# A change to a kernel

A Trainium2 kernel in raw Bass. Each change is traced through the code before it is run; then its result is given, and at the end why.

## The inputs

From the reference program:

~~~python
kernel_name = 'mk_gnn_resnorm_d4_gnn_r16_d8a6ab'
~~~

The reference program's inputs, by name, type and shape:

~~~text
x: float32 [6250, 128]
src: int32 [206250]
dst: int32 [206250]
edge_attr_50: float32 [206250, 50]
edge_type_16: int32 [206250]
edge_weight: float32 [206250]
node_type_8: int32 [6250]
L0_gnn_W: float32 [128, 128]
L0_gnn_att_src: float32 [4, 32]
L0_gnn_att_dst: float32 [4, 32]
L0_gnn_gat_bias: float32 [128]
L0_gnn_skip_W: float32 [128, 128]
L0_gnn_skip_b: float32 [128]
L0_gnn_ln_g: float32 [128]
L0_gnn_ln_b: float32 [128]
L1_gnn_Wlin: float32 [128, 128]
L1_gnn_blin: float32 [128]
L1_gnn_gamma: float32 [128]
L1_gnn_beta: float32 [128]
L1_gnn_Wg: float32 [128, 128]
L1_gnn_bg: float32 [128]
L2_gnn_type_emb: float32 [8, 128]
L2_gnn_Wk: float32 [256, 128]
L2_gnn_Wq: float32 [256, 128]
L2_gnn_Wv: float32 [256, 128]
L2_gnn_rel_scale: float32 [16, 8]
L2_gnn_Wo: float32 [128, 128]
L2_gnn_bo: float32 [128]
L2_gnn_Wskip: float32 [256, 128]
L2_gnn_gamma: float32 [128]
L2_gnn_beta: float32 [128]
L3_gnn_mlp_w1: float32 [128, 50]
L3_gnn_mlp_b1: float32 [128]
L3_gnn_mlp_w2: float32 [128, 128]
L3_gnn_mlp_b2: float32 [128]
L3_gnn_lin1_w: float32 [128, 128]
L3_gnn_lin2_w: float32 [128, 128]
L3_gnn_lin2_b: float32 [128]
L3_gnn_lin_w: float32 [128, 128]
L3_gnn_lin_b: float32 [128]
~~~

## The kernel

This version passes the check below. Parts that the changes do not touch are left out, as marked.

~~~python
from contextlib import ExitStack
import numpy as np
import concourse.bass as bass
from concourse import mybir
F32 = mybir.dt.float32
BF16 = mybir.dt.bfloat16
I32 = mybir.dt.int32
U32 = mybir.dt.uint32
ALU = mybir.AluOpType
ACT = mybir.ActivationFunctionType
AX = mybir.AxisListType
P = 128
N = 6250
E = 206250
KT = 4
SLOTS = 4
ROUND = KT * SLOTS
NR = -(-E // (P * ROUND))
T = NR * ROUND
EP = T * P
# ... lines 21 to 28 left out
NT = NP // P
HALF = ROUND // 2
RW = ROUND * P
PAIRS = NR // 2
RELQ = -(-NR // 4)
RELP = -(-NR // 2)
# ... lines 35 to 41 left out
TP = -(-T // P)
# ... lines 43 to 49 left out
BIG = 1e30
LN_EPS, BN_EPS, SM_EPS = 1e-5, 1e-5, 1e-16
LN2 = float(np.log(2.0))
SP_CAP = 20.0
TW = 5660
PACE, LAG = 62, 60
class Steps:
    def __init__(self, engine, sem, base=0):
        self.engine, self.sem, self.base, self.n = engine, sem, base, 0
    def mark(self, ins):
        ins.then_inc(self.sem, 1)
        self.n += 1
    def settle(self):
        self.engine.wait_ge(self.sem, self.base + self.n)
    def link(self, ins):
        self.mark(ins)
        self.settle()
class Arena:
    def __init__(self, tensor, lo, hi):
        self.t, self.at, self.hi = tensor, lo, hi
    def take(self, *dims, parts=P, dtype=F32):
        n = int(np.prod(dims))
        words = n if dtype in (F32, I32, U32) else -(-n // 2)
        v = self.t[0:parts, self.at:self.at + words]
        self.at += words
        assert self.at <= self.hi, (self.at, self.hi)
        if dtype != F32:
            v = v.bitcast(dtype)
        names = "abcd"[:len(dims)]
        if len(dims) == 1:
            return v
        return v.rearrange(f"p ({' '.join(names)}) -> p {' '.join(names)}", **dict(zip(names, dims)))
def over(ap, *shape):
    while len(ap.shape) < len(shape):
        ap = ap.unsqueeze(len(ap.shape))
    return ap.to_broadcast(list(shape))
def build(nc, a, out):
    ctx = ExitStack()
    with ctx:
# ... lines 89 to 95 left out
        def met(engine, i=None):
# ... lines 97 to 114 left out
        rel_d = scratch("relation_rows", (P, (T + ROUND) * H2))
# ... lines 116 to 119 left out
        AC = sb("AC", [P, T * 2 * H0])
        PM = sb("PM", [P, T * H2])
        TMP = sb("TMP", [P, TW])
        lr = sb("lr", [P, T])
        src_idx = sb("src_idx", [P, T], U32)
        first_i = sb("first_i", [1, T], I32)
        narrow_i = sb("narrow_i", [1, 1], I32)
        iota_f = sb("iota_f", [P, P])
# ... lines 128 to 145 left out
        PS = [ctx.enter_context(nc.psum_tensor(f"ps{i}", [P, 2, 512], F32)) for i in range(4)]
# ... lines 147 to 157 left out
        def table_rows(d, c, width):
            return d[bass.ds(c * CN, CN), 0:width].rearrange("(t p) f -> p t f", p=P)
        def row_bc(name, n=P, parts=P):
            return a[name].partition_broadcast(parts)
        def col_in(name):
            return a[name].rearrange("(f o) -> f o", o=1)
        ld_w, ld_bounds, ld_marks, ld_rows, ld_prev, ld_next, ld_dst, ld_first, ld_round, ld_new, ld_late, ld_idx = (
# ... lines 165 to 169 left out
        A = Arena(TMP, 0, TW)
        B = Arena(PM, 0, T * H2)
        new_seg = B.take(T)
        dst_i = B.take(T, dtype=I32)
        dst_b = B.take(T, dtype=I32)
        firstb = B.take(T, dtype=I32)
        rfirstb = B.take(T, dtype=I32)
        back = B.take(T)
        own = B.take(TP * P, dtype=I32)
        prev_i = A.take(TP * P, dtype=I32)
        next_i = A.take(TP * P, dtype=I32)
        rows_l = A.take(TP, P)
        marks = A.take(5, TP, dtype=I32)
        bounds = A.take(2 * NR, dtype=I32)
        span = A.take(NR)
        nar, away, ahead = A.take(1), A.take(1), A.take(1)
        base = A.take(TP)
        any_brk = A.take(2, TP)
        iw = A.take(P, dtype=I32)
        ip = A.take(1, dtype=I32)
        by_att = A.take(P)
        starts, stops = prev_i.bitcast(F32), next_i.bitcast(F32)
        A = Arena(AC, 0, T * 2 * H0)
# ... lines 193 to 202 left out
        with nc.Block() as block:
            @block.sync
            def _(sp):
# ... lines 206 to 212 left out
                sp.dma_start(src_idx[:, :], a["src_et"][:, 0:T]).then_inc(ld_idx, 16)
                sp.dma_start(WA[:, 0:P], a["L0_gnn_W"]).then_inc(ld_late, 16)
                sp.dma_start(WA[:, P:2 * P], a["L0_gnn_skip_W"]).then_inc(ld_late, 16)
                lo = 0
                for n, hi in enumerate(STORED):
                    sp.wait_ge(split, 7 * (n + 1))
                    met(sp)
                    sp.dma_start(tab0_d[lo * P:hi * P, :].rearrange("(t p) f -> p t f", p=P), h_rows[:, lo:hi, :]).then_inc(st0, 16)
                    lo = hi
# ... lines 222 to 233 left out
            def _(pool):
# ... lines 235 to 243 left out
                pool.affine_select(out=headmap[:, :], in_=headmap[:, :], compare_op=ALU.is_ge, fill=0.0, base=0,
                                   pattern=[[1, P]], channel_multiplier=-C2).then_inc(c0, 1)
                pool.affine_select(out=headmap4[:, :], in_=headmap4[:, :], compare_op=ALU.is_ge, fill=0.0, base=0,
                                   pattern=[[1, P]], channel_multiplier=-C0).then_inc(c0, 1)
                pool.wait_ge(c0, 9)
                pool.affine_select(out=headmap[:, :], in_=headmap[:, :], compare_op=ALU.is_ge, fill=0.0, base=C2 - 1,
                                   pattern=[[-1, P]], channel_multiplier=C2).then_inc(c0, 1)
                pool.affine_select(out=headmap4[:, :], in_=headmap4[:, :], compare_op=ALU.is_ge, fill=0.0, base=C0 - 1,
                                   pattern=[[-1, P]], channel_multiplier=C0).then_inc(c0, 1)
            @block.scalar
            def _(act):
                for ready, dst, src in ((ld_bounds, bounds, a["round_bounds"][0].partition_broadcast(P)),
                                        (ld_marks, marks, a["tile_marks"].rearrange("p (k t) -> p k t", k=5)), (ld_rows, own, a["dst_rows"]),
                                        (ld_prev, prev_i, a["dst_prev_rows"]), (ld_dst, dst_i, a["dst_et"]),
                                        (ld_first, firstb, a["dst_first"][0].partition_broadcast(P)),
                                        (ld_round, rfirstb, a["dst_round_first"][0].partition_broadcast(P))):
                    act.dma_start(dst, src).then_inc(ready, 16)
                for n in range(GROUPS):
                    tiles = slice(n * GROUP, n * GROUP + len(group_tiles(n)))
                    products = group_bank(n)[:, 0:len(group_tiles(n)) * ROW0].rearrange("p (t f) -> p t f", f=ROW0)
                    act.wait_ge(mm, n + 1)
                    nc.scalar.copy(h_rows[:, tiles, 0:P + H0], products[:, :, 0:P + H0]).then_inc(evac, 1)
# ... lines 266 to 278 left out
            def _(dve):
                s = Steps(dve, v0)
                dve.wait_ge(ld_w, 48)
                for j in range(2):
                    s.link(dve.tensor_tensor(by_att, W_ext[:, 0:P], rows[:, j * P:(j + 1) * P], ALU.mult))
                    s.link(dve.tensor_reduce(W_ext[:, P + j * H0:P + (j + 1) * H0], by_att.rearrange("p (h c) -> p h c", c=C0), AX.X, ALU.add))
                dve.sem_inc(w_ready, 1)
                dve.wait_ge(ld_bounds, 16)
                dve.wait_ge(c0, 11)
                s.mark(dve.tensor_copy(iota_f[:, :], iw))
                s.mark(dve.tensor_copy(iota_p[:, :], ip))
                s.link(dve.tensor_tensor(span, bounds[:, NR:2 * NR], bounds[:, 0:NR], ALU.subtract))
                s.link(dve.tensor_reduce(nar, span, AX.X, ALU.max))
                s.link(dve.tensor_scalar(nar, nar, float(P), None, ALU.is_lt))
                s.link(dve.scalar_tensor_tensor(span, iota_f[:, 0:NR], -float(PACE), bounds[:, 0:NR], ALU.mult, ALU.add))
                s.link(dve.tensor_reduce(ahead, span, AX.X, ALU.min))
                s.link(dve.scalar_tensor_tensor(nar, ahead, -float(LAG), nar, ALU.is_ge, ALU.mult))
                s.mark(dve.tensor_copy(narrow_i[:, :], nar[0:1, :]))
                s.mark(dve.tensor_scalar(away, nar, -1.0, None, ALU.mult))
                dve.wait_ge(ld_marks, 16)
                first_t, first_n, last_t, last_b, first_r = (marks[:, j, :] for j in range(5))
                s.mark(dve.tensor_tensor(any_brk[:, 0, :], last_t, last_b, ALU.not_equal))
                s.mark(dve.tensor_tensor(any_brk[:, 1, :], first_t, first_n, ALU.not_equal))
                s.link(dve.tensor_tensor(base, first_r, first_t, ALU.subtract))
                s.link(dve.tensor_scalar(base, base, nar, None, ALU.mult))
# ... lines 304 to 306 left out
                s.link(dve.tensor_tensor(rows_l, own.rearrange("p (t e) -> p t e", e=P), over(base, P, TP, P), ALU.subtract))
                dve.sem_inc(rows_ready, 1)
                lo, sp_ = 0, Steps(dve, split)
                for hi in STORED:
                    left = asd[:, lo:hi, H0:2 * H0]
                    dve.wait_ge(evac, 2 * -(-hi // GROUP))
                    for j in range(PIECES):
                        kept = h_rows[:, lo:hi, P + H0:TAB0].bitcast(BF16)[:, :, j * H0:(j + 1) * H0]
                        sp_.link(dve.tensor_copy(kept, left))
                        if j < PIECES - 1:
                            sp_.link(dve.tensor_copy(piece[:, lo:hi, :], kept))
                            sp_.link(dve.tensor_tensor(rest[:, lo:hi, :], left, piece[:, lo:hi, :], ALU.subtract))
                            left = rest[:, lo:hi, :]
                    lo = hi
                dve.wait_ge(ld_prev, 16)
                dve.wait_ge(ld_next, 16)
                s.mark(dve.tensor_tensor(starts, own, prev_i, ALU.not_equal))
                s.link(dve.tensor_tensor(stops, own, next_i, ALU.not_equal))
                s.mark(dve.tensor_scalar(starts, starts, -BIG, None, ALU.mult))
                s.link(dve.tensor_scalar(stops, stops, -BIG, None, ALU.mult))
                dve.sem_inc(brk_done, 1)
                dve.wait_ge(ld_dst, 16)
                dve.wait_ge(ld_first, 16)
                dve.wait_ge(ld_round, 16)
                s.mark(dve.tensor_tensor(lr[:, :], dst_i, firstb, ALU.subtract))
                s.link(dve.tensor_tensor(back, firstb, rfirstb, ALU.subtract))
                s.mark(dve.scalar_tensor_tensor(lr[:, :], back, nar, lr[:, :], ALU.mult, ALU.add))
                s.mark(dve.scalar_tensor_tensor(first_i[:, :], back[0:1, :], away[0:1, :], firstb[0:1, :], ALU.mult, ALU.add))
                s.mark(dve.tensor_scalar(padneg[:, :], dst_i[:, T - ROUND:T], float(N), -BIG, ALU.is_ge, ALU.mult))
                dve.wait_ge(ld_new, 16)
                s.mark(dve.tensor_tensor(new_seg, dst_i, dst_b, ALU.not_equal))
                s.mark(dve.tensor_reduce(head_of[:, :], ident[0:QR, 0:QR].rearrange("q (t h) -> q h t", h=H0), AX.X, ALU.add))
                s.mark(dve.tensor_reduce(tile_of[:, :], ident[0:QR, 0:QR].rearrange("q (t h) -> q t h", h=H0), AX.X, ALU.add))
# ... lines 340 to 342 left out
        def layer_norm(dve, s, t, q, sm, vr, rs, var_ready, rstd_ready, count):
            s.link(dve.tensor_reduce(sm, t, AX.X, ALU.add))
# ... lines 345 to 347 left out
            s.link(dve.tensor_reduce(vr, q, AX.X, ALU.add))
# ... lines 349 to 363 left out
        def either(engine, program):
            narrow = engine.value_load(narrow_i[0:1, 0:1], min_val=0, max_val=1)
            with engine.If(narrow > 0):
                program(True)
            with engine.Else():
                program(False)
        def first_node(engine, tile):
            return engine.value_load(first_i[0:1, bass.ds(tile, 1)], min_val=0, max_val=N)
        def sum_place(narrow, b, k):
            if narrow:
                return b // 2, 0, b % 2 == 0 and k == 0, b % 2 == 1 and k == KT - 1
            return b % 2, k * P, True, True
# ... lines 376 to 398 left out
        def onehot(dve, dst, n):
            return dve.tensor_tensor(
                dst, iota_f[:, :].unsqueeze(1).to_broadcast([P, KT, P]),
                over(lr[:, bass.ds(n * KT, KT)], P, KT, P), ALU.is_equal)
        GROUPS4 = -(-NT // KT)
        BATCHES = ((0, 4), (4, 8), (8, GROUPS4))
# ... lines 405 to 410 left out
        def group_ps(bank, n):
            return PS[bank // 2][:, bank % 2, 0:len(tiles_of(n)) * P].rearrange("p (k f) -> p k f", f=P)
        def variance(dve, s, st, w, at):
            me, mo = st[:, at, 1], st[:, at, 4]
            s.mark(dve.tensor_tensor(w["diff"][:, at], me, mo, ALU.subtract))
# ... lines 416 to 427 left out
        def first_round(u):
            r = -(-(KT * P * (u + 1) + LAG) // PACE) + 1
            return r if r < NR else None
        def due(i, stages):
            return [(u, i - first_round(u)) for u in range(GROUPS4) if first_round(u) is not None and 0 <= i - first_round(u) < stages]
        def left_over(narrow, stages):
# ... lines 434 to 436 left out
            rest = [(u, k) for u in begun for k in range(stages) if first_round(u) + k >= NR]
# ... lines 438 to 441 left out
        ohT_done, oh_done, msg_done, agg, acc_step = (sem("gat_dst_onehot"), sem("gat_onehot"), sem("gat_messages"), sem("gat_sums"), sem("gat_added"))
# ... lines 443 to 453 left out
        A = Arena(PM, T, T * H2)
        g = A.take(2, ROUND, GW)
        oh = A.take(SLOTS, KT, P)
# ... lines 457 to 462 left out
        A = Arena(TMP, 0, TW)
# ... lines 464 to 483 left out
        et, eq = A.take(2, KT, P), A.take(2, KT, P)
# ... lines 485 to 495 left out
        iota_ps, iota_pp = PS[3][:, 1, 0:P], PS[3][:, 1, P:P + 1]
# ... lines 497 to 504 left out
        def load_round_window(sp, i, windows, table, ready):
            if i < NR:
# ... lines 507 to 512 left out
        def by_pairs(engine, round_):
# ... lines 514 to 516 left out
            round_(PAIRS, NR - 1, 0, True)
        def straight(round_):
            for i in range(NR):
                round_(i // 2, i, i % 2, i == NR - 1)
# ... lines 521 to 539 left out
        with nc.Block() as block:
            @block.sync
            def _(sp):
                def program(narrow):
                    def load_rows(i):
                        sp.dma_start(lrb[:, :, :].rearrange("p b e -> p (b e)"), lrow_d[0, bass.ds(i * RW, RW)].partition_broadcast(P)).then_inc(lr_ready, 16)
                    def load_breaks(i, par):
                        if not narrow:
                            sp.dma_start(tbrk[:, 0, :, par * ROUND:(par + 1) * ROUND], tbrk_d[:, bass.ds(i * ROUND, ROUND)].partition_broadcast(H0)).then_inc(brk_ready[par], 16)
                        elif i % 4 == 0:
                            sp.dma_start(tbrk[:, i // 4 % 2, :, :], tbrk_d[:, i * ROUND:(i + 4) * ROUND].partition_broadcast(H0)).then_inc(tile_brk_ready, 16)
                        for d in range(2):
                            sp.dma_start(brk[:, par, d, :], brk_d[d, bass.ds(i * RW, RW)].rearrange("(t e) -> t e", e=P).unsqueeze(1).to_broadcast([ROUND, H0, P])).then_inc(brk_ready[par], 16)
# ... lines 553 to 602 left out
            def _(pe):
                pe.sem_inc(agg, AHEAD)
                pe.sem_inc(ad_mm, 2)
                def program(narrow):
# ... lines 607 to 622 left out
                    def unit(u, k):
# ... lines 624 to 627 left out
                        if k == 0:
                            r = first_round(u)
                            pe.wait_ge(acc_step, 2 * r + 6 if narrow and r is not None else 2 * NR + 8 if narrow else T + 8)
# ... lines 631 to 660 left out
                    def sums(i, b, par):
# ... lines 662 to 667 left out
                        for k in range(KT):
                            o, row_ = oh[:, b, k, :], g[:, par, b * KT + k, :]
                            bank, c, start, stop = sum_place(narrow, b, k)
                            if narrow:
                                m = nc.tensor.matmul(PS[1][:, par, 0:GW], o, row_, start=b + k == 0, stop=b + k == SLOTS + KT - 2)
                            else:
                                nc.tensor.matmul(PS[bank][:, 0, c:c + P], row_[:, 0:P], o, start=start, stop=stop)
                                m = nc.tensor.matmul(PS[bank][0:Z0, 1, c:c + P], row_[:, P:GW], o, start=start, stop=stop)
# ... lines 676 to 733 left out
            def _(act):
                def program(narrow):
# ... lines 736 to 754 left out
                    def unit(u, k):
# ... lines 756 to 769 left out
                        if k == 5:
                            act.wait_ge(end_scaled, u + 1)
                            for j, t_ in enumerate(tiles_of(u)):
                                nc.scalar.activation(xn[:, t_, :], et[:, u % 2, j, :], ACT.Identity, scale=w["rstd"][:, t_:t_ + 1],
# ... lines 774 to 799 left out
            def _(dve):
                def dst_onehot(i, b):
                    dve.wait_ge(lr_ready, 16 * (i + 1))
                    dve.wait_ge(ad_mm, i * SLOTS + b + 1)
                    dve.tensor_tensor(ohT[:, b % 2, :], lrb[:, b, :], iota_pp.to_broadcast([P, KT * P]), ALU.is_equal).then_inc(ohT_done, 1)
                def keep_dst_scores(i):
                    dve.wait_ge(ad_mm, i * SLOTS + SLOTS + 2)
                    dve.tensor_reduce(adS[:, :, :], adp.rearrange("p (t c h) -> p t h c", c=PIECES, h=H0), AX.X, ALU.add).then_inc(ad_kept, 1)
                def between(i, b, last):
# ... lines 809 to 812 left out
                    dve.tensor_tensor(oh[:, b, :, :], iota_ps.unsqueeze(1).to_broadcast([P, KT, P]),
                                      over(lr[:, bass.ds(n * KT, KT)], P, KT, P), ALU.is_equal).then_inc(oh_done, 1)
                def messages(i, b, par):
                    h = g[:, par, b * KT:(b + 1) * KT, 0:P].rearrange("p k (h c) -> p k h c", c=C0)
                    dve.tensor_tensor(h, h, over(wts[:, b * KT:(b + 1) * KT, :], P, KT, H0, C0), ALU.mult).then_inc(msg_done, 1)
                def program(narrow):
# ... lines 819 to 902 left out
                    def unit(u, k):
# ... lines 904 to 966 left out
                        if k == 8:
                            dve.wait_ge(lin_kept, u + 1)
                            lo = u * KT * P
# ... lines 970 to 984 left out
                dve.tensor_copy(iota_ps, iota_f[:, :]).then_inc(acc_step, 1)
# ... lines 986 to 1033 left out
        gath, oh_done, agg, acc_step = sems("gcn_gathered", DEEP), sem("gcn_onehot"), sem("gcn_sums"), sem("gcn_added")
# ... lines 1035 to 1037 left out
        A = Arena(TMP, 0, TW)
        oh = A.take(2, ROUND, P)
        g = [A.take(KT, P) for _ in range(3)]
        A = Arena(PM, 0, T * H2)
# ... lines 1042 to 1050 left out
        A = Arena(PM, A.at + KT * 3 * P, T * H2)
        st = A.take(NT, 6)
        bg = A.take(P)
        A = Arena(rows, P, 3 * P)
# ... lines 1055 to 1084 left out
        iota_ps, rel_iota = PS[3][:, 1, 0:P], PS[3][:, 1, P:P + 1]
        rel_ps = PS[2][:, 0, 0:2 * ROUND * H2].rearrange("p (r g j h) -> p r g j h", r=2, g=2, h=H2)
        with nc.Block() as block:
            @block.sync
            def _(sp):
                def load_types(n):
                    sp.dma_start(types, a["rel_pack"][n].unsqueeze(1).to_broadcast([KINDT, NREL, 4 * P])).then_inc(ty_ready, 16)
# ... lines 1092 to 1100 left out
                sp.dma_start(out_bias, a["L2_gnn_bo"].partition_broadcast(NTYPE)).then_inc(hp_ld, 16)
                sp.wait_ge(hp, 4)
                for j in range(3):
                    sp.dma_start(tyrow[32 * j:32 * j + NTYPE, :], a["type_row"][0].partition_broadcast(NTYPE)).then_inc(tr_ld, 16)
# ... lines 1105 to 1117 left out
            def _(pe):
# ... lines 1119 to 1121 left out
                def program(narrow):
                    def product(u, j):
                        t_ = tiles_of(u)[j]
                        bank = (bank_x, bank_z, bank_y, bank_z)[j]
# ... lines 1126 to 1135 left out
                        nc.tensor.matmul(bank, oh8b[:, t_ * P:(t_ + 1) * P], T8b, start=False, stop=True, skip_group_check=True).then_inc(kvq_mm, 1)
                    def unit(u, k):
                        if k == 0:
                            r = first_round(u)
                            pe.wait_ge(acc_step, r + 7 if narrow and r is not None else NR + 8 if narrow else T + 8)
# ... lines 1141 to 1190 left out
            def _(act):
                act.sem_inc(rel_kept, 2)
                def program(narrow):
                    def unit(u, k):
# ... lines 1195 to 1215 left out
                        if k in (5, 6):
                            for j, t_ in enumerate(tiles_of(u)):
# ... lines 1218 to 1221 left out
                                bank = (bank_x, bank_z, bank_y, bank_z)[j]
                                act.wait_ge(kvq_mm, t_ + 1)
                                nc.scalar.copy(staging(u)[:, j, :], bank[:, 0:3 * P]).then_inc(kvq_copied, 1)
                                nc.scalar.copy(skip[:, t_, :], bank[:, 3 * P:4 * P]).then_inc(kvq_copied, 1)
# ... lines 1226 to 1247 left out
                act.dma_start(rel_d[:, T * H2:(T + ROUND) * H2], ones[:, 0:ROUND * H2]).then_inc(rel_stored[RELQ % 2], 16)
# ... lines 1249 to 1251 left out
            def _(dve):
                def edge_onehot(i, par):
                    dve.tensor_tensor(oh[:, par, :, :], iota_ps.unsqueeze(1).to_broadcast([P, ROUND, P]),
                                      over(lr[:, bass.ds(i * ROUND, ROUND)], P, ROUND, P), ALU.is_equal).then_inc(oh_done, 1)
                def edge_types(n):
                    dve.wait_ge(ty_ready, 16 * (n + 1))
                    dve.wait_ge(rel_mm, n + 1)
                    dve.tensor_tensor(oh16.rearrange("p r h e -> p (r h e)"), types, rel_iota.to_broadcast([P, 4 * P]), ALU.is_equal).then_inc(ty_done, 1)
# ... lines 1260 to 1347 left out
                dve.tensor_copy(iota_ps, iota_f[:, :]).then_inc(acc_step, 1)
# ... lines 1349 to 1357 left out
        ohT_done, oh_done, msg_done, agg, acc_step, scored = (sem("hgt_dst_onehot"), sem("hgt_onehot"), sem("hgt_messages"), sem("hgt_sums"), sem("hgt_added"),
                                                              sem("hgt_scored"))
# ... lines 1360 to 1370 left out
        A = Arena(PM, 0, T * H2)
        g = A.take(2, ROUND, KVW)
        oh = A.take(SLOTS, KT, P)
        lrb = A.take(SLOTS, KT * P)
        A = Arena(TMP, 0, TW)
# ... lines 1376 to 1390 left out
        iota_ps, iota_pp = PS[3][:, 1, 0:P], PS[3][:, 1, P:P + 1]
        STEPS, AHEAD = 8, 2 * SLOTS
        flat_q = "p t h -> p (t h)"
        with nc.Block() as block:
            @block.sync
            def _(sp):
                def load_rel(i, par):
                    sp.dma_start(relw[:, par, 0, :, :].rearrange(flat_q), rel_d[:, bass.ds(i * ROUND * H2, ROUND * H2)]).then_inc(rel_ready[par], 16)
                def load_rels(q):
                    lo, hi = 4 * q, min(4 * q + 4, NR)
                    sp.dma_start(relw[:, q % 2, 0:hi - lo, :, :].rearrange("p r t h -> p (r t h)"),
                                 rel_d[:, lo * ROUND * H2:hi * ROUND * H2]).then_inc(rel_ready[q % 2], 16)
                def program(narrow):
                    def load_rows(i, h):
                        sp.dma_start(lrb[:, 2 * h:2 * h + 2, :].rearrange("p b e -> p (b e)"),
                                     lrow_d[0, bass.ds((i * 2 + h) * HALF * P, HALF * P)].partition_broadcast(P)).then_inc(lr_ready[h], 16)
# ... lines 1407 to 1542 left out
            def _(dve):
                def dst_onehot(i, b):
                    dve.wait_ge(lr_ready[b // 2], 16 * (i + 1))
                    dve.wait_ge(q_mm, i * SLOTS + b - 1)
                    dve.tensor_tensor(ohT[:, b % 2, :], lrb[:, b, :], iota_pp.to_broadcast([P, KT * P]), ALU.is_equal).then_inc(ohT_done, 1)
                def first_dst_onehots():
                    for b in range(2):
                        dve.wait_ge(lr_ready[0], 16)
                        dve.tensor_tensor(ohT[:, b, :], lrb[:, b, :], iota_pp.to_broadcast([P, KT * P]), ALU.is_equal).then_inc(ohT_done, 1)
                def edge_onehot(i, b):
                    n = i * SLOTS + b
                    dve.wait_ge(agg, n + 1 + SLOTS)
                    dve.tensor_tensor(oh[:, b, :, :], iota_ps.unsqueeze(1).to_broadcast([P, KT, P]),
                                      over(lr[:, bass.ds(n * KT, KT)], P, KT, P), ALU.is_equal).then_inc(oh_done, 1)
                def score(j, i, b, par):
# ... lines 1558 to 1563 left out
                    s.mark(dve.tensor_reduce(dot[:, b * KT:(b + 1) * KT, :], prod.rearrange("p k (h c) -> p k h c", c=C2), AX.X, ALU.add))
                def messages(i, b, par):
                    v = g[:, par, b * KT:(b + 1) * KT, P:2 * P].rearrange("p k (h c) -> p k h c", c=C2)
                    dve.tensor_tensor(v, v, over(wts[:, b * KT:(b + 1) * KT, :], P, KT, H2, C2), ALU.mult).then_inc(msg_done, 1)
                def program(narrow):
# ... lines 1569 to 1577 left out
                    def keep_reference(i, par, first, count):
                        dve.wait_ge(acc_step, count)
                        dve.tensor_copy(acc2[32:33, 1, bass.ds(first, P)], ref_b[32:33, par, 0:1].to_broadcast([1, P])).then_inc(ref_kept, 1)
# ... lines 1581 to 1596 left out
                    def round_(j, i, par, last):
# ... lines 1598 to 1607 left out
                        s.mark(dve.tensor_reduce(best, sc.rearrange(flat_q), AX.X, ALU.max))
# ... lines 1609 to 1612 left out
                        s.link(dve.tensor_reduce(best_row, chain[0:1, 0:P], AX.X, ALU.max))
                        s.link(dve.scalar_tensor_tensor(pair[:, par, 0:1], best_row, -1.0, pair[:, 1 - par, 0:1], ALU.mult, ALU.min))
                        s.mark(dve.tensor_tensor(pair[:, par, 1:2], pair[:, par, 0:1], pair[:, 1 - par, 0:1], ALU.subtract))
# ... lines 1616 to 1628 left out
                        messages(i, 0, par)
                        if narrow:
                            next_score(0)
                            messages(i, 1, par)
# ... lines 1633 to 1635 left out
                            messages(i, 2, par)
                            messages(i, 3, par)
# ... lines 1638 to 1646 left out
                        for b in range(1, SLOTS):
                            messages(i, b, par)
# ... lines 1649 to 1654 left out
                    for b in range(SLOTS):
                        score(0, 0, b, 0)
                        if b < 2:
                            dve.wait_ge(lr_ready[1], 16)
                            dve.wait_ge(q_mm, b + 1)
                            dve.tensor_tensor(ohT[:, b, :], lrb[:, b + 2, :], iota_pp.to_broadcast([P, KT * P]), ALU.is_equal).then_inc(ohT_done, 1)
                    rounds(dve, round_, narrow)
                dve.tensor_copy(iota_ps, iota_f[:, :]).then_inc(acc_step, 1)
# ... lines 1663 to 1677 left out
                for j in range(3):
                    part_ = bsplit[32 * j:32 * j + 1, :].rearrange("p (k f) -> p k f", f=P)
                    s.link(dve.tensor_copy(part_, brow.unsqueeze(1).to_broadcast([1, KT, P])))
                    s.link(dve.tensor_copy(bres, part_[:, 0, :]))
                    s.link(dve.tensor_tensor(brow, brow, bres, ALU.subtract))
# ... lines 1683 to 1694 left out
        A = Arena(TMP, 0, TW)
        cw = A.take(T)
        after_cw = A.at
        wq, wk = A.take(T), A.take(T, dtype=I32)
# ... lines 1699 to 1704 left out
        ZB = 13
        ZW = 33
        reference = ref_b[:, (NR - 1) % 2, 0:1]
        def sums_t(k):
            lo, hi = k * ZB, min(k * ZB + ZB, NT)
            return slice(lo, hi), PS[k // 2][:, k % 2, 0:(hi - lo) * ZW].rearrange("p (t z) -> p t z", z=ZW)
# ... lines 1711 to 1717 left out
        with nc.Block() as block:
            @block.sync
            def _(sp):
                sp.dma_start(cw, a["w_et"]).then_inc(w_ld, 16)
# ... lines 1722 to 1726 left out
            def _(pool):
                s = Steps(pool, cd)
                pool.wait_ge(w_ld, 16)
                s.link(pool.tensor_scalar(wk, cw, 0.05, None, ALU.mult))
                s.link(pool.tensor_copy(wq, wk))
                s.link(pool.tensor_scalar(wq, wq, -20.0, None, ALU.mult))
                s.link(pool.tensor_tensor(wq, wq, cw, ALU.add))
                pool.wait_ge(cs, 1)
                s.link(pool.tensor_tensor(wq, wq, wq, ALU.mult))
                s.link(pool.tensor_scalar(cw, wq, -1.0, 1.0, ALU.mult, ALU.add))
            @block.tensor
            def _(pe):
# ... lines 1739 to 1773 left out
                for lo, hi in BATCHES:
                    turn_inverse(lo)
                    for n in range(lo, hi):
# ... lines 1777 to 1779 left out
                for lo, hi in BATCHES:
                    turn_x(lo)
                    for n in range(lo, hi):
# ... lines 1783 to 1786 left out
            def _(act):
# ... lines 1788 to 1822 left out
                def finish(lo, hi):
                    keep_x(lo)
                    for n in range(lo, hi):
# ... lines 1826 to 1846 left out
                nc.scalar.activation(wq, wq, ACT.Sin, scale=float(np.pi) / 20).then_inc(cs, 1)
# ... lines 1848 to 1854 left out
            def _(dve):
# ... lines 1856 to 1860 left out
                def attended(j, between=None):
# ... lines 1862 to 1874 left out
                    lo, hi = BATCHES[j]
                    for n in range(lo, hi + 2):
                        if n < hi:
                            numerators(n)
                        if lo <= n - 1 < hi:
                            with_skip(n - 1)
                        if n - 2 >= lo:
                            stats(n - 2)
                        if n == lo + 2 and between is not None:
# ... lines 1884 to 1891 left out
                def affine(j):
                    for n in range(*BATCHES[j]):
                        at = nodes_of(n)
                        dve.wait_ge(flat, n + 1)
                        s.mark(dve.tensor_tensor(y[:, at, :], y[:, at, :], gamma.unsqueeze(1).to_broadcast([P, at.stop - at.start, P]), ALU.mult))
                    s.settle()
                    for n in range(*BATCHES[j]):
                        at = nodes_of(n)
                        dve.tensor_tensor(y[:, at, :], y[:, at, :], beta.unsqueeze(1).to_broadcast([P, at.stop - at.start, P]), ALU.add).then_inc(y_ready, 1)
# ... lines 1901 to 1919 left out
                for k in range(4):
                    at, ps = sums_t(k)
                    dve.wait_ge(z_t, k + 1)
                    dve.tensor_scalar(age[:, at], ps[:, :, 32], reference, 0.0, ALU.subtract, ALU.max).then_inc(aged, 1)
# ... lines 1924 to 1953 left out
        z_mm, sp_act, sp_done, w_mm, msg_done, oh_done, agg, acc_step, softs = (sem("sch_z"), sem("sch_log"), sem("sch_softplus"), sem("sch_filters"),
            sem("sch_messages"), sem("sch_onehot"), sem("sch_sums"), sem("sch_added"), sem("sch_act"))
        A = Arena(PM, 0, T * H2)
        end_ld, lin_mm, unit_soft, soft_ready, out_mm, out_read, end_var, end_ln, end_rstd, end_scaled, end_x, out_st, end_dve = (sem("sch_end_loads"),
            sem("sch_end_lin2"), sem("sch_end_soft"), sem("sch_end_soft_ready"), sem("sch_end_products"), sem("sch_end_read"), sem("sch_end_var"),
            sem("sch_end_ln"), sem("sch_end_rstd"), sem("sch_end_scaled"), sem("sch_end_x"), sem("sch_end_stored"), sem("sch_end_dve"))
        attr = A.take(2, RW, parts=NG)
        e_, so, et = A.take(2, KT * P), A.take(2, KT * P), A.take(2, KT, P)
        ex = A.take(2, 2, KT * P)
        soft = A.take(2, KT * P)
        msg = A.take(2, KT, P)
        oh = A.take(2, KT, P)
        A = Arena(TMP, after_cw, TW)
        g = A.take(SLOTS, KT, P)
        st = A.take(NT, 6)
        w = {k: A.take(NT) for k in ("diff", "var", "mean2", "rstd", "shift")}
        lb = A.take(P)
        STAGES = 8
        def unit_row(u):
            return PS[2][:, 0 if u == GROUPS4 - 1 else 1, 0:len(tiles_of(u)) * P]
        def unit_ps(u):
# ... lines 1975 to 1980 stand in the diff
            @block.sync
            def _(sp):
                def load_attr(i):
                    sp.dma_start(attr[:, i % 2, :], a["attrT"][:, i * RW:(i + 1) * RW]).then_inc(attr_ready[i % 2], 16)
                def program(narrow):
# ... lines 1986 to 1989 left out
                    for i in range(NR):
                        if i + 2 < NR:
# ... lines 1992 to 2005 left out
            def _(pool):
                for i in range(NR):
# ... lines 2008 to 2015 left out
            def _(pe):
# ... lines 2017 to 2028 left out
                def sums(i, b, n, narrow):
# ... lines 2030 to 2032 left out
                        sum_bank_free(pe, acc_step, i, b, narrow)
                    elif b == 0:
                        pe.wait_ge(acc_step, i + 8)
                    for k in range(KT):
                        bank, c, start, stop = (0, 0, b + k == 0, b + k == SLOTS + KT - 2) if narrow else sum_place(narrow, b, k)
                        m = nc.tensor.matmul(sb_[bank][:, c:c + P], msg[:, b % 2, k, :], oh[:, b % 2, k, :], start=start, stop=stop)
                    m.then_inc(agg, 1)
                def program(narrow):
                    def unit(u, k):
                        if k == 0:
                            r = first_round(u)
                            pe.wait_ge(acc_step, r + 7 if narrow and r is not None else NR + 8 if narrow else T + 8)
# ... lines 2045 to 2047 left out
                        if k == 2:
                            pe.wait_ge(soft_ready, u + 1)
                            for j, t_ in enumerate(tiles_of(u)):
                                m = nc.tensor.matmul(unit_ps(u)[:, j, :], so[:, u % 2, j * P:(j + 1) * P], linw, start=True, stop=True)
# ... lines 2052 to 2071 left out
            def _(act):
                def program(narrow):
                    def unit(u, k):
                        at, nt = nodes_of(u), len(tiles_of(u))
                        if k == 1:
                            e = e_[:, u % 2, 0:nt * P]
# ... lines 2078 to 2087 left out
                        if k == 6:
                            act.wait_ge(end_scaled, u + 1)
                            for j, t_ in enumerate(tiles_of(u)):
                                nc.scalar.activation(xn[:, t_, :], et[:, u % 2, j, :], ACT.Identity, scale=w["rstd"][:, t_:t_ + 1],
                                                     bias=w["shift"][:, t_:t_ + 1]).then_inc(end_x, 1)
                    for i in range(NR):
# ... lines 2094 to 2108 left out
            @block.vector
            def _(dve):
                def softplus(i, b, n):
# ... lines 2112 to 2125 stand in the diff
                        at = AC[:, bass.ds(first_node(dve, i * ROUND), P)]
                        dve.wait_ge(agg, (i + 1) * SLOTS + 2)
                        dve.wait_ge(acc_step, i + 8)
                        dve.tensor_tensor(at, at, sb_[0][:, 0:P], ALU.add).then_inc(acc_step, 1)
                    def unit(u, k):
                        at, nt = nodes_of(u), len(tiles_of(u))
                        if k == 1:
                            dve.wait_ge(unit_soft, 3 * u + 3)
                            soft_ = so[:, u % 2, 0:nt * P]
                            s.link(dve.scalar_tensor_tensor(soft_, unit_row(u), l2b, e_[:, u % 2, 0:nt * P], ALU.add, ALU.max))
                            s.link(dve.tensor_scalar(soft_, soft_, -LN2, None, ALU.add))
                            dve.sem_inc(soft_ready, 1)
                        if k == 2:
                            t = et[:, u % 2, 0:nt, :]
# ... lines 2140 to 2144 left out
                            s.link(dve.tensor_tensor(t, t, lb.unsqueeze(1).to_broadcast([P, nt, P]), ALU.add))
                            for j, t_ in enumerate(tiles_of(u)):
                                s.mark(dve.bn_stats(out=st[:, t_, :], in_=et[:, u % 2, j, :]))
# ... lines 2148 to 2154 left out
                    def round_(i, last):
                        for b in range(SLOTS):
                            n = i * SLOTS + b
                            if b + 1 < SLOTS:
                                softplus(i, b + 1, n + 1)
                            elif not last:
# ... lines 2161 to 2167 stand in the diff
                        if narrow:
                            if last:
                                add_round(i)
# ... lines 2171 to 2176 stand in the diff
                            round_(i, False)
                    else:
                        with dve.Fori(0, NR - 1) as i:
                            round_(i, False)
                    round_(NR - 1, True)
                    for u, k in left_over(narrow, STAGES):
                        unit(u, k)
                dve.memset(acc1, 0.0).then_inc(acc_step, 1)
                dve.sem_inc(acc_step, 7)
                dve.sem_inc(sp_done, SLOTS)
                dve.sem_inc(msg_done, SLOTS)
                dve.sem_inc(w_mm, 2)
                dve.sem_inc(agg, 2)
                either(dve, program)
_WEIGHTS = ["L0_gnn_W", "L0_gnn_skip_W", "L0_gnn_gat_bias", "L0_gnn_skip_b", "L0_gnn_ln_g", "L0_gnn_ln_b", "L1_gnn_blin", "L1_gnn_gamma",
# ... lines 2192 to 2194 left out
def kernel(**inputs):
# ... lines 2196 to 2200 left out
    def edges(v, fill, shift=0):
        v = _np.concatenate([v, _np.full((EP - E,) + v.shape[1:], fill, v.dtype)])
# ... lines 2203 to 2205 left out
    def by_tile(v):
        return v.reshape(T, P).T
# ... lines 2208 to 2212 left out
    arrays |= {k + "_T": i[k].T for k in _TRANSPOSED}
    dst = edges(i["dst"], N)
    arrays |= {
        "x": nodes(i["x"]), "xT": nodes(i["x"]).T,
        "src_et": _np.concatenate([_np.ascontiguousarray(by_tile(edges(i["src"], 0))).view(_np.uint32), _np.zeros((P, ROUND), _np.uint32)], 1),
        "dst_et": by_tile(dst), "dst_new_et": by_tile(_np.where(_np.arange(EP) % RW == 0, -1, edges(i["dst"], N, -1)).astype(dst.dtype)),
        "dst_first": dst[::P].reshape(1, T),
        "dst_round_first": _np.repeat(dst[::RW], ROUND).reshape(1, T),
        "round_bounds": _np.concatenate([dst[::RW], dst[RW - 1::RW]]).reshape(1, 2 * NR),
        "tile_marks": _np.concatenate([spread(v, 1) for v in (dst[::P], edges(i["dst"], N, 1)[P - 1::P], dst[P - 1::P], edges(i["dst"], N, -1)[::P],
                                                             _np.repeat(dst[::RW], ROUND))], axis=1),
        "dst_rows": spread(dst, P), "dst_prev_rows": spread(edges(i["dst"], N, -1), P), "dst_next_rows": spread(edges(i["dst"], N, 1), P),
        "w_et": by_tile(edges(i["edge_weight"], 0)), "rel_pack": _np.concatenate([edges(i["edge_type_16"], 0), _np.zeros(RELP * 2 * RW - EP, _np.int32)]).reshape(RELP, 2, KINDT, 2 * P).transpose(0, 2, 1, 3).reshape(RELP, KINDT, 4 * P),
        "attrT": edges(i["edge_attr_50"], 0).T, "type_row": nodes(i["node_type_8"]).reshape(1, NP),
# ... lines 2227 to 2238 left out
~~~

## The check

Each version is built for the chip and then run in the instruction-level simulator with its race detector on. The run must end, and the outputs must be finite and agree with the reference within bounds. A version can fail by a data race, a semaphore race, a deadlock, NaN or inf, wrong values, a read of memory that it has not written, or a refusal by the build. The simulator fills memory that was never written with NaN and refuses most reads of bytes that still belong to an earlier tile. The race detector takes semaphore waits and drains, with what follows from them, as order. Queue order serves between TensorE's matmuls and transposes, except in the row-tile case below; on another engine it does not order a compute instruction's write after an earlier compute instruction's read, whatever the distance. It also counts as data races, when nothing orders them, two engines on one PSUM bank and 32-partition quadrant, reads included; two matmuls from different row tiles of one tiling mode into one bank and quadrant; and two Pool instructions in which different Q7 cores both read or both write the same 16 partitions, the cores being counted from each operand's start partition. A wait on an engine's compute instruction covers its earlier compute instructions. Most reads of SBUF or PSUM bytes last written under another tensor's name are refused, padding included.

## Change 1, to the kernel above

~~~diff
--- before.py
+++ after.py
@@ -1975,6 +1975,7 @@
             return unit_row(u).rearrange("p (k f) -> p k f", f=P)
         zh = [PS[0], PS[3]]
         zb = [zh[b // 2][:, b % 2, :] for b in range(SLOTS)]
+        iota_ps = PS[2][:, 0, 3 * P:4 * P]
         wb = [PS[1][:, j, :].rearrange("p (k f) -> p k f", f=P) for j in range(2)]
         sb_ = [PS[2][:, j, :] for j in range(2)]
         with nc.Block() as block:
@@ -2112,14 +2113,14 @@
                     dve.wait_ge(sp_act, 2 * i + b // 2 + 1)
                     dve.wait_ge(w_mm, n + 1)
                     dve.scalar_tensor_tensor(soft[:, b % 2, :], zb[b], b1, ex[:, b // 2, b % 2, :], ALU.add, ALU.max).then_inc(sp_done, 1)
-                def messages(i, b, n):
+                def messages(i, b, n, narrow):
                     dve.wait_ge(w_mm, n + 3)
                     dve.wait_ge(gath[b], 16 * KT * (i + 1))
                     dve.wait_ge(agg, n + 1)
                     dve.tensor_tensor(msg[:, b % 2, :, :], wb[b % 2], g[:, b, :, :], ALU.mult).then_inc(msg_done, 1)
                     for k in range(KT):
                         t_ = bass.ds(n * KT + k, 1)
-                        m = dve.scalar_tensor_tensor(oh[:, b % 2, k, :], iota_f[:, :], lr[:, t_], cw[:, t_].to_broadcast([P, P]), ALU.is_equal, ALU.mult)
+                        m = dve.scalar_tensor_tensor(oh[:, b % 2, k, :], iota_ps if narrow else iota_f[:, :], lr[:, t_], cw[:, t_].to_broadcast([P, P]), ALU.is_equal, ALU.mult)
                     m.then_inc(oh_done, 1)
                 def program(narrow):
                     def add_round(i):
@@ -2161,7 +2162,7 @@
                                 softplus(i + 1, 0, n + 1)
                             if narrow and b == 0 and i > 0:
                                 add_round(i - 1)
-                            messages(i, b, n)
+                            messages(i, b, n, narrow)
                             if not narrow:
                                 accumulate(dve, acc_step, agg, 2, i, b, narrow, lambda first: AC[:, bass.ds(first, P)],
                                            lambda bank, c: sb_[bank][:, c:c + P])
@@ -2171,6 +2172,8 @@
                             for u, k in due(i, STAGES):
                                 unit(u, k)
                     s = Steps(dve, end_dve)
+                    if narrow:
+                        s.link(dve.tensor_copy(iota_ps, iota_f[:, :]))
                     softplus(0, 0, 0)
                     if narrow:
                         for i in range(NR - 1):
~~~

### Trace

1. The hunks in order.
 - Hunk 1: `iota_ps = PS[2][:, 0, 3 * P:4 * P]`, columns 384 to 511 of PS[2] bank 0.
 - Hunk 2: `messages` gains `narrow`; in narrow its four one-hot instructions take `iota_ps` in place of `iota_f[:, :]`.
 - Hunk 3: the call passes `narrow`.
 - Hunk 4: in narrow, a linked `tensor_copy(iota_ps, iota_f[:, :])` before `softplus(0, 0, 0)`.

2. Legality. The one-hot is a `scalar_tensor_tensor` whose first tensor is now fp32 PSUM, with `cw` broadcast from SBUF and `lr` as pointer scalar. That is one PSUM tensor input, within the limit of one that the Trainium skill's PSUM page gives for VectorE. Output `oh` stays in SBUF. The copy writes 4-byte elements to PSUM, which is legal.

3. Who writes the bytes before the first read? The copy does, under the same tensor ps2, and `s.link` marks and settles before `softplus(0,0,0)`. `s = Steps(dve, end_dve)` is at base 0, and the same object goes on counting in `unit`. The first read is therefore ordered and the bytes are written.

4. Can something overwrite the iota? In narrow `sums` uses `(0, 0, ...)`, so `sb_[0][:, 0:P]`, columns 0 to 127. `unit_row` uses bank 0 only for u = GROUPS4-1: NT is 49 if NP is N rounded up to 128 (that line is left out), GROUPS4 = 13, one tile in the last group, columns 0 to 127. A `start=True` clears written-bits over the bank, not data. The values survive.

5. Does sharing the bank cause a conflict? `sb_[0] = PS[2][:, 0, :]` is the same bank 0 as `iota_ps`, over all 128 partitions. TensorE writes it in every narrow `sums`, `nc.tensor.matmul(sb_[bank][:, c:c + P], msg[...], oh[...])`. VectorE reads it in every one-hot. Disjoint columns do not help: the Trainium skill's PSUM page has the collision by bank and quadrant. An order is needed between each one-hot read and each sum.

6. The waits of `messages` for n. `dve.wait_ge(agg, n + 1)`, with `dve.sem_inc(agg, 2)` at the start and one increment per sums call. At n = 1 (round 0, b = 1): agg >= 2 holds from the pre-increment, no sums needed. At n = 2: agg >= 3, sums(0) done. At n = 5: agg >= 6, sums 0 to 3 done, not sums(4). So messages(n) covers sums(n-2) and leaves sums(n-1) open.

7. First trip. messages(0) raises msg_done and oh_done; that data is what sums(0) consumes. DVE then runs softplus(2) and messages(1), whose four one-hots read bank 0. Nothing in the agg wait holds messages(1) until sums(0) ends, so the four matmuls of sums(0) may be writing the bank.

8. Does `w_mm` close it? messages(n) waits w_mm >= n+3, with 2 pre-incremented: filters 0 to n done. That would cover sums(n-1) only if TensorE issued sums(n-1) before filter n. The loop order at lines 2052 to 2071 is left out. The printed evidence points the other way: DVE runs softplus(n) before messages(n-1), so filter n is ready earlier than sums(n-1). `gath[b]` concerns gathers and gives no order against TensorE sums. `softplus(n+1)` asks only w_mm >= n+2, weaker.

9. Could sums(n-1) instead wait for one-hot n, so the read comes first? At a round's end `add_round(i-1)` runs before messages(i,0) and waits `agg >= i*SLOTS + 2`, meaning sums(4i-1) done before one-hot 4i. A uniform lag like that would deadlock there, so it is not the order.

10. Middle and last trips. For b = 0 with i > 0, the `add_round` wait has all earlier sums finished, so that one-hot is safe. For b = 1, 2, 3 the same opening as step 7 recurs: round 20, b = 1, n = 81, agg >= 82 covers sums through 79 while sums(80) is free. In the final round, n = 4*NR-1 leaves sums(n-1) open likewise.

11. The old read of `iota_f` in SBUF had no such exposure. The non-narrow branch is unchanged. Semaphore counts are unchanged apart from one self-waited end_dve step, so no deadlock appears.

12. Forecast: a PSUM bank conflict between VectorE one-hot reads of n and TensorE sums of n-1 in PS[2] bank 0, first at messages(1) against sums(0). The remaining doubt is the unprinted TensorE issue order.

Verdict before the run: it fails with a data race (chance of passing: 8 in 100).

### Result

The version failed with a data race.

~~~text
PsumBankConflict: PSUM bank conflict (core 0): DVE READ(ps2) and the earlier PE WRITE(ps2) both use PSUM bank 4, partitions 0-31, and nothing orders them: the earlier instruction is PE instruction #10734 and engine DVE is only synchronized with PE instructions through #10730.
Prior Instruction I-82337 :  PE Matmult out=[dt.float32@ps2_set:[[1024, 128], [1, 128]]] in=[dt.float32@PM_set+11648:[[12928, 128], [1, 128]], dt.float32@PM_set+10624:[[12928, 128], [1, 128]]] start_tensor_calc=False stop_tensor_calc=False tile_size=(128, 128) tile_position=(0, 0)  update:S[sch_sums]++1
Current Instruction I-92635 : DVE TensorScalarPtr out=[dt.float32@PM_set+11776:[[12928, 128], [1, 128]]] in=[dt.float32@ps2_set+384:[[1024, 128], [1, 128]], dt.float32@lr_set+4:[[1616, 128], [1, 1]], dt.float32@TMP_set+4:[[5660, 128], [0, 128]]] op0=AluOpType.is_equal reverse0=False op1=AluOpType.mult reverse1=False apply_transpose=False is_tensor_scalar_addr=False is_scalar_tensor_tensor=True is_tensor_tensor_scan=False negate_second_output=False 
~~~

## Trying a fix

Step 7 found it. `lr_set+4` and `PM_set+11776` identify the DVE read as the first one-hot of `messages` at n = 1; PE #10734, reading `PM_set+10624` and `PM_set+11648`, is the last matmul of sums(0), while DVE's order stops at #10730.

~~~diff
--- before.py
+++ after.py
@@ -2119,4 +2119,6 @@
                     dve.wait_ge(agg, n + 1)
                     dve.tensor_tensor(msg[:, b % 2, :, :], wb[b % 2], g[:, b, :, :], ALU.mult).then_inc(msg_done, 1)
+                    if narrow:
+                        dve.wait_ge(agg, n + 2)
                     for k in range(KT):
                         t_ = bass.ds(n * KT + k, 1)
~~~

With 2 added beforehand, `agg` at n + 2 means sums(n-1) is complete; sums(n) likely waits for `oh_done`, so bank reads and writes alternate. At b = 0 `add_round` already waits for that count, after the same softplus, so the lag is feasible there. The risk is deadlock at b = 1 to 3 if left-out PE code puts work needing a later softplus before sums(n-1); issuing the message product first lessens it. Chance of passing: 90 in 100.

The patched version passed the check.

The run confirms that waiting for `agg` at n + 2 clears the conflict without deadlock in the simulator; the patched version was not run on a chip. The patch cures the fault and keeps `iota_ps`, giving up the overlap of the one-hots of n with sums(n-1) at b = 1 to 3. At b = 0 it adds no order. That sums(n) waits for `oh_done` rests on left-out lines, as the forecast's "likely" admits.

## Why change 1 failed

The deciding rule is in the Trainium skill's PSUM page: two engines on one bank and 32-partition quadrant need an order, whatever the address. Before the change the one-hots of n read `iota_f` in SBUF and touched no PSUM bank that sums(n-1) writes, so they needed no order against sums(n-1). They needed one against sums(n-2), which reads the half of `oh` that they overwrite, and `dve.wait_ge(agg, n + 1)` gives it. `add_round` reads that bank behind its own `agg` wait.

A chip would be exposed too: by that page an overlap raises `PSUM_COLLISION`, and colliding reads mostly return wrong data. No chip run is shown.

The trace in hindsight. Steps 5 to 7 decided it, naming messages(1) against sums(0), the pair in the message. GROUPS4 is 13 if NP is N rounded up to 128, which step 4 said openly that it assumed.

Step 8 rested on the TensorE order in left-out lines, and the result settles that doubt for the first trip. The message shows only that pair, so it does not confirm the later trips in step 10. The patched version's pass shows that a wait for sums(n-1) before the one-hots of n is feasible.

To carry over. When a constant operand is moved into a PSUM bank, check every access to it against every other engine's use of that bank and quadrant, not just its columns. Count how far behind the existing semaphore waits let the other engine's writes run.
